# A change to a kernel

A Trainium2 kernel in raw Bass. Each change is traced through the code before it is run; then its result is given, and at the end why.

## The inputs

From the reference program:

~~~python
kernel_name = 'mk_vit_tower_d2_tok_img256_r4_281842'
~~~

The reference program's inputs, by name, type and shape:

~~~text
x: float32 [16, 64, 128, 64]
L0_tok_W: float32 [64, 1152]
L0_attn_qkv_w: float32 [192, 64]
L0_attn_qkv_b: float32 [192]
L0_attn_proj_w: float32 [64, 64]
L0_attn_proj_b: float32 [64]
L0_attn_bias_table: float32 [104]
L0_ffn_route_id: int32 [64]
L0_ffn_Wi: float32 [128, 64]
L0_ffn_bi: float32 [128]
L0_ffn_Wr: float32 [2, 16, 128, 128]
L0_ffn_br: float32 [2, 16, 128]
L0_ffn_Ws: float32 [2, 1, 128, 128]
L0_ffn_bs: float32 [2, 1, 128]
L0_ffn_Wo: float32 [64, 128]
L0_ffn_bo: float32 [64]
L1_attn_qkv_w: float32 [192, 64]
L1_attn_proj_w: float32 [64, 64]
L1_attn_proj_b: float32 [64]
L1_ffn_Wg: float32 [64, 8]
L1_ffn_bg: float32 [8]
L1_ffn_W1: float32 [8, 64, 128]
L1_ffn_b1: float32 [8, 128]
L1_ffn_W2: float32 [8, 128, 64]
L1_ffn_b2: float32 [8, 64]
~~~

## The kernel

This version passes the check below. Parts that the changes do not touch are left out, as marked.

~~~python
from contextlib import ExitStack
import concourse.bass as bass
from concourse import mybir
F32 = mybir.dt.float32
BF16 = mybir.dt.bfloat16
I32 = mybir.dt.int32
ALU = mybir.AluOpType
ACT = mybir.ActivationFunctionType
AX = mybir.AxisListType
B, C, T, V_LEN = 16, 64, 128, 64
N_TOK = 1024
P = 128
JT = N_TOK // P
H, HD = 8, 8
HID = 128
E = 8
G = 4
EPS = 1e-5
PARTS = 3
PROD = PARTS * PARTS * HD
WINDOW = 7
K_MAX = 96
K_NAT = 96
K_ALL = K_MAX + PARTS
UNITS = 16
HEAD_GROUPS = [(0, 1, 2, 3, 4, 5, 6, 7)]
ROWS_H = 0
HEADS = 4
SUPER = 32
SUPERS = 4
N_ACC = SUPERS // 2
LEAD = 14
TURN = 5
RING_USES = SUPER + 1
TILES = 8
ATTN = SUPERS * SUPER
DMA_QK = (PARTS + 1) * PARTS * 16
DMA_MAX = HEADS * 16
N_TILES = 2 * B * ATTN
SLOTS = 4
BATCH = 2 * SLOTS
M_ROW = 96
FAR = 2.0 ** 100
SIDE_BANKS = {
# ... lines 45 to 49 left out
    def __init__(self, k, c):
        self.k, self.c = k, c
    def __add__(self, n):
        return Lin(self.k + n.k, self.c + n.c) if isinstance(n, Lin) else Lin(self.k, self.c + n)
    __radd__ = __add__
    def __sub__(self, n):
        return self + (-n)
    def __mul__(self, n):
        return Lin(self.k * n, self.c * n)
    __rmul__ = __mul__
def side_parts(stages):
    for name, b, *more in stages:
        n = 8 if name == "CR" else max(len(SIDE_BANKS.get(name, ())), 1)
        for k in range(n):
            yield (name, b, k, k == n - 1, *more)
def buffer_of(a, b):
    if isinstance(b, int):
        if (a, b) == (0, 0):
            return 1
        if (a, b) == (1, B - 1):
            return 0
    return a
def loads_before(a, b):
    if isinstance(b, int):
        if (a, b) == (0, 0):
            return 0
        if (a, b) == (1, B - 1):
            return b
    return b - 1 if a == 0 else b + 1
def tiles_before_free(a, b):
    if a == 0:
        return 0 if isinstance(b, int) and b == 0 else (2 * b - 2) * ATTN
    return 2 * b * ATTN if isinstance(b, int) and b == B - 1 else (2 * b + 1) * ATTN
def side_schedule(r, f1, f2, f3, first=False, last=False):
    at = {n: [] for n in range(2 * ATTN)}
    def put(n, name, b, *more, every=2):
        for k, part in enumerate(side_parts([(name, b, *more)])):
            at[n + every * k].append(part)
    def middle_of(b, n):
        for dn, name, *more in ((0, "COMB"), (1, "CR"), (13, "PROJ", 0), (15, "LN1", "a"),
                                (21, "LN2", "a"), (22, "BO"), (30, "TR", "a"), (35, "H1"), (41, "L0"),
                                (47, "L1"), (53, "WO"), (56, "LN1", "1"), (62, "LN2", "1"),
                                (71, "TR", "1"), (77, "QK", 1), (83, "QV", 1)):
            put(n + dn, name, b, *more, every={"COMB": 4, "CR": 1}.get(name, 2))
    def short_middle_of(b, n):
        for dn, name, *more in ((0, "COMB"), (0, "CR"), (10, "PROJ", 0), (12, "LN1", "a"),
                                (15, "LN2", "a"), (15, "BO"), (21, "TR", "a"), (25, "H1"), (29, "L0"),
                                (33, "L1"), (37, "WO"), (39, "LN1", "1"), (42, "LN2", "1"),
                                (48, "TR", "1"), (52, "QK", 1), (56, "QV", 1), (58, "SCR", 1),
                                (59, "VC", 1), (62, "RL", 1)):
            put(n + dn, name, b, *more, every={"COMB": 4, "CR": 1}.get(name, 2))
# ... lines 101 to 186 left out
LOOP_FROM, LOOP_TO = 2, B - 2
def side_counts(side, before):
    found, now = {}, dict(before)
    steps = side if isinstance(side, dict) else {0: side}
    for s in sorted(steps):
        for n, (name, _, k, is_last, *_) in enumerate(steps[s]):
            found[s, n] = dict(now)
            if is_last:
                now[name] = now.get(name, 0) + 1
            if name in SIDE_BANKS:
                bank = f"bank{SIDE_BANKS[name][k]}"
                now[bank] = now.get(bank, 0) + 1
    return found, now
NAMES = ["LX", "TOKA", "TOKB", "TOKC", "LN1", "LN2", "TR", "QK", "QV", "SCR", "VC", "RL", "HO0", "HO1",
         "COMB", "CR", "ZK", "PROJ", "BO", "H1", "L0", "L1", "WO", "GATE", "RANK", "MT", "OUT", "WCL", "WCA",
         "bank0", "bank1", "FWA", "FWB"] + [f"FY{k}" for k in range(E + 1)]
def counted_phases():
    now, out = dict.fromkeys(NAMES, 0), []
    for phase in program_phases():
        side = phase[3]
# ... lines 207 to 214 left out
    return out
def super_of(kind, it, q):
    n = q // SUPERS
    if kind == "first":
        a, b = 0, n
    elif kind == "last":
        a, b = 1, B - 1 + n
    elif n == 0:
        a, b = 0, it + 1
    elif n == 1:
        a, b = 1, it
    else:
        a, b = (1, B - 1) if isinstance(it, int) and it == B - 2 else (0, it + 2)
    return a, b, q % 2, q % SUPERS // 2
def before_phase(kind, it):
    if kind == "first":
        return None
    if kind == "last":
        return 1, B - 2
    return (0, 0) if isinstance(it, int) and it == 0 else (1, it - 1)
def tower_kernel(nc, x, w_dft, dft, const, onehot, qk_w, v_w, pw, qk_scale, wi, routed, shared, wo, bo,
                 table, route, wg, w1, b2, w2, out):
    with ExitStack() as ctx:
        def sb(name, shape, dt=F32):
            return ctx.enter_context(nc.sbuf_tensor(name, shape, dt))
        def bank(name):
            return ctx.enter_context(nc.psum_tensor(name, [P, 512], F32))
        def sem(name):
            return ctx.enter_context(nc.semaphore(name))
        QA = [sb(f"q_rows{a}", [K_ALL, H, N_TOK], BF16) for a in (0, 1)]
        KA = [sb(f"k_rows{a}", [K_ALL, H, N_TOK], BF16) for a in (0, 1)]
        VZ = [sb(f"v_padded{a}", [P, JT, H, 32]) for a in (0, 1)]
        prob = sb("prob", [P, TILES, 512])
# ... lines 248 to 255 left out
        AB = sb("patch_halves", [P, N_TOK])
# ... lines 257 to 259 left out
        XT = sb("ln_rows", [P, N_TOK])
        QF = sb("qk_f32", [P, N_TOK])
        PT = sb("qk_parts", [P, PARTS, N_TOK], BF16)
        Vn = sb("v_natural", [P, JT, 64])
        rec = sb("reciprocals", [64, 512])
        OT = sb("attn_rows", [P, N_TOK])
        WC = sb("group_weights", [P, G, 2, HID + 1])
        WS = sb("shared_weights", [P, 2, HID + 1])
        HE = sb("hidden", [P, SLOTS, N_TOK])
# ... lines 269 to 274 left out
        CT = sb("const", [P, n_const])
        ident, every_head, head_up = CT[:, 0:P], CT[:, P:2 * P], CT[:, 2 * P:3 * P]
        w_low = prob[0:18, 4:8, :].rearrange("p (a b) c -> p a (b c)", a=2)
        at = 4 * P
        low, upp = CT[:, at:at + 64], CT[:, at + 64:at + 128]
# ... lines 280 to 284 left out
        WQK = [sb(f"w_qk{a}", [P, P]) for a in (0, 1)]
        WV = [sb(f"w_v{a}", [P, 64]) for a in (0, 1)]
        WP = [sb(f"w_proj{a}", [P, 64]) for a in (0, 1)]
        scl = sb("qk_scale", [P, 1])
        WI = sb("w_in", [P, HID])
        WO = sb("w_out", [P, 64])
        bob = sb("b_out", [P, 64])
        WG = sb("w_gate", [P, E])
# ... lines 293 to 298 left out
        scr = [nc.dram_tensor(f"q_scratch{a}", (PARTS, 64, N_TOK), BF16, kind="Internal").ap()
               for a in (0, 1)]
        scr_k = [nc.dram_tensor(f"k_scratch{a}", (H, PARTS, HD, N_TOK), BF16, kind="Internal").ap()
                 for a in (0, 1)]
        NAT = [bank("nat0"), bank("nat1"), bank("nat2")]
        ST = [bank("st0"), bank("st1")]
        ACC = bank("acc")
        SIDE = [bank("side0"), bank("side1")]
# ... lines 307 to 311 left out
        maxrow_in = [sem("maxrow_in0"), sem("maxrow_in1")]
        st_ready, exp_done, pv_done = sem("st_ready"), sem("exp_done"), sem("pv_done")
        acc_free = sem("acc_free")
        side_full = [sem("side_full0"), sem("side_full1")]
# ... lines 316 to 329 left out
        PHASES = counted_phases()
        block = ctx.enter_context(nc.Block())
        def counter(reg):
            def at(n):
                if isinstance(n, Lin):
                    if n.k:
                        assert n.k * LOOP_FROM + n.c > 0 and n.k > 0, (n.k, n.c)
                        return reg[0] * n.k + n.c
                    n = n.c
                return max(n, 0)
            return at
        def run_phases(eng, reg, body):
            for kind, it, n0, side, found in PHASES:
                if kind == "loop":
                    with eng.Fori(LOOP_FROM, LOOP_TO) as r:
                        reg[0] = r
                        body("pair", it, n0, side, found)
                else:
                    body(kind, it, n0, side, found)
        def over(n, d):
            return Lin(n.k // d, n.c // d) if isinstance(n, Lin) else n // d
        def n_tiles(kind):
            return 2 * ATTN if kind == "pair" else ATTN
        def vc_index(a, b):
            if a == 1:
                return 2 * b + 3 if isinstance(b, Lin) or b < B - 1 else 2 * b + 2
            return 2 * b if isinstance(b, Lin) or b > 0 else 1
        N_SET_DMA = [0]
        SET_DVE, SET_POOL, SET_PE, SET_ACT = 14, 9, 2, 0
        @block.sync
        def _(eng):
            reg = [None]
            at = counter(reg)
            def alone(_):
                eng.sem_inc(sp_passed, 1)
            n_dma = [0]
            def load(dst, src, done=s_dma):
                eng.dma_start(dst, src).then_inc(done, 16)
                n_dma[0] += 16 if done is s_dma else 0
            def load_x(b, half):
                item = x[b if isinstance(b, int) else reg[0] * b.k + b.c]
                for hh in range(2):
                    eng.dma_start(xt[64 * hh:64 * hh + 64, :, :],
                                  item.rearrange("c (m h j) v -> c m h (j v)", h=2, j=4)
                                  [:, 8 * half:8 * half + 8, hh]).then_inc(x_in, 16)
                if half == 0:
                    for hh in range(2):
                        eng.dma_start(xe[64 * hh:64 * hh + 64, :], item[:, T - 1, :]).then_inc(edge_in, 16)
            load(dftc[:, :], dft, s_dft)
            load(w_low, w_dft[:, 0:32].rearrange("f (a o) c -> f a (o c)", a=2), s_dft)
# ... lines 380 to 384 left out
            load(CT[:, 3 * P:n_const], const[:, 3 * P:n_const])
            load(prob[0:2 * WINDOW, 0:2, :], onehot.rearrange("r (a c) -> r a c", a=2))
            for c7 in range(WINDOW):
                load(T3[c7:c7 + 1, :], table[WINDOW - 1 - c7:2 * WINDOW - 1 - c7].unsqueeze(0))
# ... lines 389 to 416 left out
            eng.wait_ge(s_dma, n_dma[0])
            def max_dma(kind, it, n0, q, last=False):
                a, b, g, half = super_of(kind, it, q)
                v0 = over(n0, SUPER)
                turn = RING_USES * (v0 + q + 1) + (0 if last else TURN)
                alone(eng.wait_ge(nat_free, at(turn + 1)))
                for hh in range(HEADS):
                    eng.dma_start(QA[buffer_of(a, b)][K_MAX:K_ALL, HEADS * g + hh, half * 512:half * 512 + 512],
                                  mrow[4 * PARTS * hh:4 * PARTS * hh + 4 * PARTS, q % 2, :])\
                        .then_inc(maxrow_in[q % 2], 16)
            def side_stage(stage, n):
# ... lines 428 to 432 left out
                elif name == "SCR":
                    u = buffer_of(more[0], b)
                    alone(eng.wait_ge(split_p, at(3 * (n["SCR"] + 1))))
                    alone(eng.wait_ge(qk_in[u], at(DMA_QK * loads_before(more[0], b))))
# ... lines 437 to 439 left out
                elif name == "RL":
                    a = more[0]
                    u = buffer_of(a, b)
                    alone(eng.wait_ge(scr_out, at(16 * (1 + PARTS) * (n["RL"] + 1))))
                    alone(eng.wait_ge(st_ready, at(tiles_before_free(a, b))))
                    if a == 1 and isinstance(b, int) and b in (0, B - 1):
                        alone(eng.wait_ge(keys_clear, 1 if b == 0 else 2))
                    for i in range(PARTS):
# ... lines 448 to 461 left out
                elif name == "OUT":
                    item = b if isinstance(b, int) else reg[0] * b.k + b.c
                    alone(eng.wait_ge(out_ready, at(b + 1)))
                    eng.dma_start(out[item].rearrange("(p j) d -> p j d", j=JT), ot[:, :, :])\
                        .then_inc(out_dma, 16)
            def body(kind, it, n0, side, found):
                if kind == "serial":
                    for k, stage in enumerate(side):
                        side_stage(stage, found[0, k])
                    return
                if kind == "first":
                    max_dma(kind, it, n0, 0)
                for n in range(n_tiles(kind)):
                    ahead = n + SUPER + LEAD
                    if ahead % SUPER == TURN:
                        q = ahead // SUPER - 1
                        if kind != "last" or q < SUPERS:
                            max_dma(kind, it, n0, q, last=(kind == "last" and q == SUPERS - 1))
                    for k, stage in enumerate(side[n]):
                        side_stage(stage, found[n, k])
# ... lines 482 to 484 left out
        def _(eng):
# ... lines 486 to 488 left out
            for part, w in enumerate((w_low, HE[0:18, 0:2, :])):
                wv = w.rearrange("f a (o c) -> f a o c", c=64)
                for o in range(32):
                    for c in (0, 64):
                        mm = eng.matmul(SIDE[part][c:c + 64, o * 16:o * 16 + 16], wv[:, o // 16, o % 16, :],
                                        dftc[:, :], start=(o == 0), stop=True, skip_group_check=True)
                mm.then_inc(s_pe, 1)
            eng.wait_ge(s_dma, N_SET_DMA[0])
            for a in range(2):
                mm = eng.matmul(NAT[a][0:WINDOW, :], T3[:, :], prob[0:WINDOW, a, :], start=True, stop=True)
                mm.then_inc(s_pe, 1)
            eng.wait_ge(s_dve, SET_DVE)
            eng.wait_ge(s_pool, SET_POOL)
            eng.wait_ge(s_dma, N_SET_DMA[1])
            def side_bank(n, k, use=0, passed=None):
                eng.wait_ge(side_free[k], at(n[f"bank{k}"] + use))
                if passed is not None:
                    eng.sem_inc(passed, 1)
                return SIDE[k]
            def tok_block(n, dst, cols, rhs):
                for j in range(4):
                    mm = eng.matmul(dst[:, 0:cols], Wf[:, j, :, :].rearrange("p a o -> p (a o)"), rhs(j),
                                    start=(j == 0), stop=(j == 3))
                return mm
            def side_stage(stage, n, tile, slot):
                name, b, k, is_last, *more = stage
                if name in ("TOKA", "TOKB"):
                    half = name == "TOKB"
                    eng.wait_ge(x_in, at(32 * (2 * b + half + 1)))
                    if name == "TOKA" and k == 0:
                        eng.wait_ge(edge_in, at(32 * (b + 1)))
                        tok_block(n, side_bank(n, 1), 64, lambda j: xe[:, :]).then_inc(side_full[1], 1)
# ... lines 521 to 523 left out
                    for j in range(4):
                        mm = eng.matmul(bk[:, :], Wf[:, j, :, :].rearrange("p a o -> p (a o)"),
                                        xv[:, :, j, :], start=(j == 0), stop=(j == 3))
                    mm.then_inc(side_full[0], 1)
                elif name == "TOKC":
                    eng.wait_ge(ab_ready, at(3 * (b + 1)))
                    bk = side_bank(n, 0)
                    for j in range(JT):
                        mm = eng.matmul(bk[:, j * 64:j * 64 + 64], AB[:, j * P:j * P + P], fold,
                                        start=(j == 0), stop=True, skip_group_check=True)
                    mm.then_inc(side_full[0], 1)
                elif name == "TR":
                    eng.wait_ge(ln_p, at(6 * (n["TR"] + 1)))
                    eng.sem_inc(pe_passed, 1)
                    bk = side_bank(n, k, 0, pe_passed)
                    for j in range(4):
                        mm = eng.transpose(bk[0:64, j * P:j * P + P], xc[:, 4 * k + j, :], ident)
                    mm.then_inc(side_full[k], 1)
                elif name == "QK":
                    a = more[0]
                    eng.wait_ge(xt_ready, at(2 * n["TR"]))
                    bk = side_bank(n, k)
                    eng.matmul(bk[:, :], WQK[a][:, :], XT[:, k * 512:k * 512 + 512],
                               start=True, stop=True).then_inc(side_full[k], 1)
                elif name == "QV":
                    a = more[0]
                    bk = side_bank(n, 0)
                    for j in range(JT):
                        mm = eng.matmul(bk[:, j * 64:j * 64 + 64], XT[:, j * P:j * P + P], WV[a][:, :],
                                        start=(j == 0), stop=True, skip_group_check=True)
                    mm.then_inc(side_full[0], 1)
                elif name == "COMB":
                    eng.wait_ge(acc_free, at(N_ACC * (n["COMB"] + 1)))
                    bk = side_bank(n, k)
                    eng.matmul(bk[:, :], comb[:, :, :, :].rearrange("p a h d -> p (a h d)"),
                               acc_sb[:, k * 512:k * 512 + 512], start=True, stop=True)\
                        .then_inc(side_full[k], 1)
                elif name == "PROJ":
                    eng.wait_ge(tail_d, at(4 * (n["PROJ"] + 1)))
                    bk = side_bank(n, 0)
                    for j in range(JT):
                        mm = eng.matmul(bk[:, j * 64:j * 64 + 64], OT[:, j * P:j * P + P], WP[more[0]][:, :],
                                        start=(j == 0), stop=True, skip_group_check=True)
                    mm.then_inc(side_full[0], 1)
                elif name == "H1":
                    eng.wait_ge(xt_ready, at(2 * n["TR"]))
                    xg = XT[:, :].rearrange("p (j q) -> p j q", j=JT)
                    bk = side_bank(n, k)
                    for g in (2 * k, 2 * k + 1):
                        c = (g % 2) * 256
                        mm = eng.matmul(bk[:, c:c + 256], WI[:, :], xg[:, :, 32 * g:32 * g + 32],
                                        start=(g % 2 == 0), stop=True, skip_group_check=True)
                    mm.then_inc(side_full[k], 1)
                elif name in ("L0", "L1"):
                    ll = int(name[1])
# ... lines 579 to 581 left out
                    for g in (2 * k, 2 * k + 1):
                        c = (g % 2) * 256
                        mm = eng.matmul(bk[:, c:c + 256], WC[:, g, ll, 0:HID], HE[:, ll, g * 256:g * 256 + 256],
                                        start=(g % 2 == 0), stop=True, skip_group_check=True)
                    mm.then_inc(side_full[k], 1)
                elif name == "WO":
                    eng.wait_ge(hid_ready, at(6 * (b + 1)))
                    bk = side_bank(n, 0)
                    for j in range(JT):
                        mm = eng.matmul(bk[:, j * 64:j * 64 + 64], HE[:, 0, j * P:j * P + P], WO[:, :],
                                        start=(j == 0), stop=True, skip_group_check=True)
                    mm.then_inc(side_full[0], 1)
                elif name == "GATE":
                    eng.wait_ge(xt_ready, at(2 * n["TR"]))
                    bk = side_bank(n, 0)
                    for j in range(JT):
                        mm = eng.matmul(bk[:, j * E:j * E + E], XT[:, j * P:j * P + P], WG[:, :],
                                        start=(j == 0), stop=True, skip_group_check=True)
                    mm.then_inc(side_full[0], 1)
                elif name == "MT":
                    eng.wait_ge(gate_d, at(5 * (b + 1)))
                    eng.sem_inc(pe_passed, 1)
                    bk = side_bank(n, k, 0, pe_passed)
                    for j in range(4):
                        mm = eng.transpose(bk[0:2 * E, j * P:j * P + P], mask[:, 4 * k + j, :], ident)
                    mm.then_inc(side_full[k], 1)
                elif name in ("FWA", "FWB"):
                    batch = int(name == "FWB")
                    if batch == 0:
                        eng.wait_ge(mt_ready, at(2 * (b + 1)))
                    for j in range(BATCH):
# ... lines 613 to 616 left out
                        eng.matmul(ST[(slot + j) % 2][:, :],
                                   W1[:, SLOTS * batch + j // 2, :], XT[:, j % 2 * 512:j % 2 * 512 + 512],
                                   start=True, stop=True).then_inc(fw_ready, 1)
                elif name.startswith("FY"):
                    e = int(name[2:]) - 1
# ... lines 622 to 625 left out
                    for hf in range(2):
                        w, m = (B2[:, :], XT[:, hf * 512:hf * 512 + 512]) if e < 0 else \
                            (W2[:, e, :], HE[:, e % SLOTS, hf * 512:hf * 512 + 512])
                        mm = eng.matmul(SIDE[1][64 * hf:64 * hf + 64, :], w, m,
                                        start=(e < 0), stop=(e == E - 1), skip_group_check=True)
                    mm.then_inc(side_full[1] if e == E - 1 else fy_done, 1)
                elif name == "OUT":
                    eng.wait_ge(y_ready, at(b + 1))
                    eng.sem_inc(pe_passed, 1)
                    bk = side_bank(n, 0, 0, pe_passed)
                    for j in range(4):
                        mm = eng.transpose(bk[:, j * P:j * P + P], yacc[:, j * P:j * P + P], ident)
                    mm.then_inc(side_full[0], 1)
            def turn(n0, q, last=False):
                place = 0 if last else TURN
                v = over(n0, SUPER) + q
                eng.wait_ge(parts_ready, at(v))
                eng.wait_ge(nat_free, at(RING_USES * v + place - len(NAT) + 1))
                eng.matmul(NAT[place % len(NAT)][0:PARTS * 4 * HEADS, 0:P],
                           mpart[:, (q - 1) % 2, :, :, :].rearrange("p h i q -> p (h i q)"),
                           ident_b[:, :], start=True, stop=True).then_inc(nat_ready, 1)
            def nat(kind, it, n0, m):
                q, j = m // SUPER, m % SUPER
                a, b, g, half = super_of(kind, it, q)
                u = buffer_of(a, b)
                if q % SUPERS == 0 and j == 0:
                    eng.wait_ge(qk_in[u], at(DMA_QK * (loads_before(a, b) + 1)))
                place = j + (j >= TURN)
                eng.wait_ge(nat_free, at(RING_USES * (over(n0, SUPER) + q) + place - len(NAT) + 1))
                h, c, kh = HEADS * g + j // 8, half * 512 + j % 8 // 2 * P, j % 2
                eng.matmul(NAT[place % len(NAT)][:, :], QA[u][0:K_NAT, h, c:c + P],
                           KA[u][0:K_NAT, h, kh * 512:kh * 512 + 512], start=True, stop=True)\
                    .then_inc(nat_ready, 1)
            def hidden_out(side, found, n, back):
                for k, (name, b, *_) in enumerate(side.get(n, ())):
                    if name in ("FWA", "FWB"):
                        eng.wait_ge(he_ready, at(2 * BATCH * b + BATCH * (1 + (name == "FWB")) - back))
            def scores(kind, it, n0, n, side, found):
                q, i = n // SUPER, n % SUPER
                a, b, g, half = super_of(kind, it, q)
                u = buffer_of(a, b)
                if i == 0:
                    eng.wait_ge(maxrow_in[q % 2], at(DMA_MAX * (over(n0, 2 * SUPER) + q // 2 + 1)))
                eng.wait_ge(exp_done, at(n0 + n - 1))
                hidden_out(side, found, n, 1)
                hidden_out(side, found, n - 1, 0)
                t, h = i // HEADS, HEADS * g + i % HEADS
                eng.matmul(ST[n % 2][:, :], KA[u][0:K_ALL, h, t * P:t * P + P],
                           QA[u][0:K_ALL, h, half * 512:half * 512 + 512], start=True, stop=True)\
                    .then_inc(st_ready, 1)
            def pv(a, b, g, n0, first_tile):
                t = first_tile % SUPER // HEADS
                q = first_tile // SUPER
                if t == 0 and g == 0:
                    eng.wait_ge(acc_free, at(over(n0, 2 * SUPER) + q // 2))
                    if q % SUPERS == 0:
                        eng.wait_ge(vc_done, at(vc_index(a, b)))
                eng.wait_ge(exp_done, at(n0 + first_tile + HEADS))
                for hh in range(HEADS):
                    eng.matmul(ACC[32 * hh:32 * hh + 32, :], VZ[buffer_of(a, b)][:, t, HEADS * g + hh, :],
                               prob[:, (first_tile + hh) % TILES, :],
                               start=(t == 0 and g == 0), stop=(t == JT - 1 and g == 1),
                               skip_group_check=True)\
                        .then_inc(pv_done, 1)
            def body(kind, it, n0, side, found):
                if kind == "serial":
                    for k, stage in enumerate(side):
                        side_stage(stage, found[0, k], N_TILES, 0)
                    return
                if kind == "first":
                    for m in range(SUPER + LEAD):
                        if m % SUPER == TURN:
                            turn(n0, m // SUPER)
                        nat(kind, it, n0, m)
                for n in range(n_tiles(kind)):
                    for k, stage in enumerate(side[n]):
                        side_stage(stage, found[n, k], n0 + n, n)
                    ahead = n + SUPER + LEAD
                    q = ahead // SUPER
                    if ahead % SUPER == TURN and (kind != "last" or q <= SUPERS):
                        turn(n0, q, last=(kind == "last" and q == SUPERS))
                    if kind != "last" or q < SUPERS:
                        nat(kind, it, n0, ahead)
                    scores(kind, it, n0, n, side, found)
                    if n % HEADS == 1 and n > 1:
                        done = n - 1 - HEADS
                        a, b, g, _ = super_of(kind, it, done // SUPER)
                        pv(a, b, g, n0, done)
                    elif n == 1 and kind != "first":
                        pv(*before_phase(kind, it), 1, n0, -HEADS)
                if kind == "last":
                    a, b, g, _ = super_of(kind, it, SUPERS - 1)
                    pv(a, b, g, n0, ATTN - HEADS)
            run_phases(eng, reg, body)
        @block.scalar
        def _(eng):
            reg = [None]
            at = counter(reg)
            eng.wait_ge(s_dve, SET_DVE)
            eng.wait_ge(s_pool, SET_POOL)
            eng.wait_ge(s_dma, N_SET_DMA[1])
            def full(n, k, use=0):
                eng.wait_ge(side_full[k], at(n[f"bank{k}"] + use + 1))
                return SIDE[k]
            by_patch = AB[:, :].rearrange("p (j v n) -> p j v n", j=JT, n=2)
            def half_patches(bk, half):
                v = bk[:, :].rearrange("p (m v) -> p m v", m=8)
                eng.activation(by_patch[0:64, :, :, half], v[0:64], ACT.Copy)
                if half == 1:
                    eng.activation(by_patch[64:P, JT - 1, :, 0], v[64:P, 0, :], ACT.Copy)
                return eng.activation(by_patch[64:P, 0:JT - 1, :, half], v[64:P, 1:8, :], ACT.Copy)
            def side_stage(stage, n):
                name, b, k, is_last, *more = stage
                if name == "TOKA" and k == 0:
                    eng.wait_ge(h0n_ready, at(b))
                    bk = full(n, 1)
                    eng.activation(by_patch[64:P, JT - 1, :, 1], bk[64:P, 0:64], ACT.Copy)\
                        .then_inc(side_free[1], 1)
                    eng.wait_ge(side_free[1], at(n["bank1"] + 1))
                    eng.sem_inc(ab_ready, 1)
                elif name == "TOKA":
                    half_patches(full(n, 0), 0).then_inc(side_free[0], 1)
                    eng.wait_ge(side_free[0], at(n["bank0"] + 1))
                    eng.sem_inc(ab_ready, 1)
                    eng.sem_inc(x_used, 1)
                elif name == "TOKB":
# ... lines 752 to 778 left out
                    eng.wait_ge(side_free[k], at(n[f"bank{k}"] + 1))
                    eng.sem_inc(hid_ready, 1)
                    if is_last:
                        eng.sem_inc(xt_used, 1)
                elif name in ("L0", "L1"):
                    ll = int(name[1])
                    if ll == 0:
                        eng.wait_ge(wc_ready, at(b + 1))
                    bk = full(n, k)
                    for g in (2 * k, 2 * k + 1):
                        c = (g % 2) * 256
                        dst = HE[:, 1, g * 256:g * 256 + 256].rearrange("p (j q) -> p j q", j=JT) \
                            if ll == 0 else \
                            HE[:, 0, :].rearrange("p (j g q) -> p j g q", j=JT, g=G)[:, :, g, :]
                        ins = eng.activation(dst, bk[:, c:c + 256].rearrange("p (j q) -> p j q", j=JT),
                                             ACT.Relu, bias=WC[:, g, ll, HID:HID + 1])
                    ins.then_inc(side_free[k], 1)
                    eng.wait_ge(side_free[k], at(n[f"bank{k}"] + 1))
                    eng.sem_inc(hid_ready, 1)
                elif name == "MT":
                    bk = full(n, k)
                    eng.activation(XT[M_ROW:M_ROW + 2 * E, k * 512:k * 512 + 512], bk[0:2 * E, :], ACT.Copy)\
                        .then_inc(side_free[k], 1)
                    eng.wait_ge(side_free[k], at(n[f"bank{k}"] + 1))
                    eng.sem_inc(mt_ready, 1)
            def hidden(name, b, n, slot):
                batch = int(name == "FWB")
                if batch == 0:
                    eng.wait_ge(h1n_ready, at(n["WO"]))
                    eng.wait_ge(y_ready, at(b))
                else:
                    eng.wait_ge(fy_done, at(E * b + SLOTS + 1))
                for j in range(BATCH):
                    eng.wait_ge(fw_ready, at(2 * BATCH * b + BATCH * batch + j + 1))
                    eng.activation(HE[:, j // 2, j % 2 * 512:j % 2 * 512 + 512], ST[(slot + j) % 2][:, :],
                                   ACT.Gelu).then_inc(he_ready, 1)
                if batch == 1:
                    eng.wait_ge(he_ready, at(2 * BATCH * (b + 1)))
                    eng.sem_inc(xt_used, 1)
            def acc_out(half, n0, q):
                if q % SUPERS == 1:
                    eng.wait_ge(tail_d, at(4 * (over(n0, ATTN) + q // SUPERS)))
                eng.wait_ge(pv_done, at(n0 + SUPER * (q + 1)))
                eng.activation(acc_sb[:, half * 512:half * 512 + 512], ACC[:, :], ACT.Copy)\
                    .then_inc(acc_free, 1)
            def body(kind, it, n0, side, found):
                if kind == "serial":
                    for k, stage in enumerate(side):
                        if stage[0] in ("FWA", "FWB"):
                            hidden(stage[0], stage[1], found[0, k], 0)
                        side_stage(stage, found[0, k])
                    return
                for n in range(n_tiles(kind)):
                    for k, stage in enumerate(side[n]):
                        if stage[0] in ("FWA", "FWB"):
                            hidden(stage[0], stage[1], found[n, k], n)
                    eng.wait_ge(st_ready, at(n0 + n + 1))
                    eng.wait_ge(pv_done, at(n0 + n - TILES + 1))
                    eng.activation(prob[:, n % TILES, :], ST[n % 2][:, :], ACT.Exp).then_inc(exp_done, 1)
                    if n % (2 * SUPER) == 2:
                        q = n // SUPER - 1
                        if q >= 0:
                            acc_out(q % SUPERS // 2, n0, q)
                        elif kind != "first":
                            acc_out(1, n0, q)
                    for k, stage in enumerate(side[n]):
                        side_stage(stage, found[n, k])
                if kind == "last":
                    acc_out(1, n0, SUPERS - 1)
            run_phases(eng, reg, body)
        @block.vector
        def _(eng):
            reg = [None]
            at = counter(reg)
            done = [0]
            def step(ins):
                ins.then_inc(s_dve, 1)
                done[0] += 1
                eng.wait_ge(s_dve, done[0])
            step(eng.memset(XT[64:P, :], 0.0))
            for tile in (QA[0], KA[0]):
                ins = eng.memset(tile[64:K_ALL, :, :], 0.0)
            step(ins)
            step(eng.memset(KA[0][K_MAX:K_ALL, :, :], 1.0))
            eng.wait_ge(s_dma, N_SET_DMA[0])
            eng.wait_ge(s_pe, 2)
            for part in range(2):
                for hh in range(2):
                    src = SIDE[part][64 * hh:64 * hh + 64, :].rearrange("c (o a p) -> c a o p", a=2, p=8)
                    for a in range(2):
                        ins = eng.tensor_copy(
                            Wf[64 * hh:64 * hh + 64, :, a, 32 * part:32 * part + 32].rearrange("c j o -> c o j"),
                            src[:, a, :, 4 * hh:4 * hh + 4])
            step(ins)
            eng.tensor_copy(h0c[0:2 * WINDOW, :, :].rearrange("p j c -> p (j c)").bitcast(BF16),
                            prob[0:2 * WINDOW, 0:2, :].rearrange("p a c -> p (a c)"))
            step(eng.tensor_copy(ident_b[:, :], ident))
            step(eng.memset(comb[:, :, :, :], 0.0))
            strips = [m.rearrange("p (a h d) -> p a h d", a=2, h=H) for m in (every_head, head_up)]
            for c in range(HEADS):
                rows = slice(32 * c, 32 * c + 32)
                for g in range(2):
                    h = HEADS * g + c
                    eng.tensor_copy(comb[rows, :, h, :], strips[g][rows, :, h, :])
            for e in range(E):
# ... lines 884 to 903 left out
            def full(n, k, use=0):
                eng.wait_ge(side_full[k], at(n[f"bank{k}"] + use + 1))
                return SIDE[k]
            def nat3(bk):
                return bk[:, :].rearrange("p (j c) -> p j c", j=JT)
# ... lines 909 to 1006 left out
            def rows_out(n0, q, last=False):
                place = 0 if last else TURN
                use = RING_USES * (over(n0, SUPER) + q) + place
                eng.wait_ge(maxrow_in[(q - 1) % 2], at(DMA_MAX * (over(n0, 2 * SUPER) + (q - 1) // 2)))
                eng.wait_ge(nat_ready, at(use + 1))
                eng.tensor_copy(mrow[:, (q - 1) % 2, :], NAT[place % len(NAT)][0:PARTS * 4 * HEADS, 0:P])\
                    .then_inc(nat_free, 1)
            def reduce_tile(n0, m):
                q, j = m // SUPER, m % SUPER
                place = j + (j >= TURN)
                eng.wait_ge(nat_ready, at(RING_USES * (over(n0, SUPER) + q) + place + 1))
                if j == 0:
                    eng.wait_ge(negm_ready, at(over(n0, SUPER) + q - 1))
                eng.tensor_reduce(mx[:, q % 2, j // 8, j % 8 // 2, j % 2:j % 2 + 1], NAT[place % len(NAT)][:, :],
                                  AX.X, ALU.max).then_inc(nat_free, 1)
            def super_max(n0, q):
                v = over(n0, SUPER) + q
                eng.wait_ge(nat_free, at(RING_USES * (v + 1)))
                eng.wait_ge(parts_ready, at(v - 1))
                eng.tensor_reduce(neg_max[:, q % 2, :, :], mx[:, q % 2, :, :, :], AX.X, ALU.max, negate=True)\
                    .then_inc(negm_ready, 1)
            def body(kind, it, n0, side, found):
                if kind == "serial":
                    for k, stage in enumerate(side):
                        side_stage(stage, found[0, k])
                    return
                if kind == "first":
                    for m in range(SUPER + LEAD):
                        if m % SUPER == TURN:
                            rows_out(n0, m // SUPER)
                        reduce_tile(n0, m)
                        if m % SUPER == SUPER - 1:
                            super_max(n0, m // SUPER)
                for n in range(n_tiles(kind)):
                    ahead = n + SUPER + LEAD
                    q = ahead // SUPER
                    if ahead % SUPER == TURN and (kind != "last" or q <= SUPERS):
                        rows_out(n0, q, last=(kind == "last" and q == SUPERS))
                    if kind != "last" or q < SUPERS:
                        reduce_tile(n0, ahead)
                        if ahead % SUPER == SUPER - 1:
                            super_max(n0, q)
                    for k, stage in enumerate(side[n]):
                        side_stage(stage, found[n, k])
            run_phases(eng, reg, body)
        @block.gpsimd
        def _(eng):
            reg = [None]
            at = counter(reg)
            def alone(_):
                eng.sem_inc(pool_passed, 1)
            n_set = [0]
            def clear(ap, value=0.0):
                eng.memset(ap, value).then_inc(s_pool, 1)
                n_set[0] += 1
                eng.wait_ge(s_pool, n_set[0])
# ... lines 1063 to 1065 left out
            for a in (0, 1):
                clear(VZ[a][:, :, :, :])
            clear(OT[64:P, :])
            eng.wait_ge(s_dve, 1)
            clear(XT[64:65, :], 1.0)
            clear(OT[64:65, :], 1.0)
            for a in (0, 1):
                for g in range(2):
                    ins = eng.memset(VZ[a][:, :, HEADS * g:HEADS * g + HEADS, 16 * g + HD:16 * g + HD + 1], 1.0)
            ins.then_inc(s_pool, 1)
            eng.wait_ge(s_pool, SET_POOL)
            eng.wait_ge(s_dma, N_SET_DMA[1])
            def wide(col):
                return ln_s[:, col, :].unsqueeze(2).to_broadcast([P, JT, 64])
            def side_stage(stage, n):
                name, b, _, is_last, *more = stage
                if not is_last:
                    return
                if name == "LN1":
                    src = {"0": h0n, "a": h0c, "1": h1n, "m": h1c}[more[0]]
                    k6 = 6 * n["LN1"]
                    alone(eng.wait_ge(ln_d, at(2 * n["LN1"] + 1)))
                    alone(eng.wait_ge(xt_ready, at(2 * n["LN1"])))
                    alone(eng.wait_ge(gate_d, at(5 * n["RANK"])))
                    eng.tensor_scalar(ln_s[:, 1, :], ln_s[:, 0, :], 1.0 / 64, 0.0, ALU.mult, ALU.add)\
                        .then_inc(ln_p, 1)
                    alone(eng.wait_ge(ln_p, at(k6 + 1)))
                    eng.tensor_tensor(xc[:, :, :], src[:, :, :], wide(1), ALU.subtract).then_inc(ln_p, 1)
                    alone(eng.wait_ge(ln_p, at(k6 + 2)))
                    eng.tensor_tensor(sq[:, :, :], xc[:, :, :], xc[:, :, :], ALU.mult).then_inc(ln_p, 1)
                elif name == "LN2":
                    k6 = 6 * n["LN2"]
                    alone(eng.wait_ge(ln_d, at(2 * n["LN2"] + 2)))
                    eng.tensor_scalar(ln_s[:, 3, :], ln_s[:, 2, :], 1.0 / 64, EPS, ALU.mult, ALU.add)\
                        .then_inc(ln_p, 1)
                    alone(eng.wait_ge(ln_p, at(k6 + 4)))
                    eng.tensor_tensor(ln_s[:, 4, :], ln_s[:, 3, :], half_pow, ALU.pow).then_inc(ln_p, 1)
                    alone(eng.wait_ge(ln_p, at(k6 + 5)))
                    eng.tensor_tensor(xc[:, :, :], xc[:, :, :], wide(4), ALU.mult).then_inc(ln_p, 1)
                elif name == "QK":
                    q = n["QK"]
                    alone(eng.wait_ge(qk_act, at(4 * (q + 1))))
                    eng.tensor_tensor(QF[:, :], QF[:, :], PT[:, 0, :], ALU.subtract).then_inc(split_p, 1)
                    alone(eng.wait_ge(split_p, at(3 * q + 1)))
                    eng.tensor_scalar(PT[:, 1, :], QF[:, :], 1.0, 0.0, ALU.mult, ALU.add).then_inc(split_p, 1)
                    alone(eng.wait_ge(split_p, at(3 * q + 2)))
                    eng.tensor_tensor(PT[:, 2, :], QF[:, :], PT[:, 1, :], ALU.subtract).then_inc(split_p, 1)
                elif name == "VC":
                    a = more[0]
                    alone(eng.wait_ge(vn_ready, at(n["VC"] + 1)))
                    alone(eng.wait_ge(pv_done, at(tiles_before_free(a, b))))
                    for g in range(2):
                        heads = slice(HEADS * g, HEADS * g + HEADS)
                        ins = eng.tensor_copy(VZ[buffer_of(a, b)][:, :, heads, 16 * g:16 * g + HD],
                                              Vn[:, :, :].rearrange("p j (h d) -> p j h d", d=HD)[:, :, heads, :])
                    ins.then_inc(vc_done, 1)
                elif name == "HO0":
                    alone(eng.wait_ge(h1n_ready, at(b)))
                    alone(eng.wait_ge(h0n_ready, at(b + 1)))
                    eng.tensor_copy(h0c[:, :, :], h0n[:, :, :]).then_inc(ho0, 1)
                elif name == "HO1":
                    alone(eng.wait_ge(out_ready, at(b)))
                    alone(eng.wait_ge(h1n_ready, at(b + 1)))
                    eng.tensor_copy(h1c[:, :, :], h1n[:, :, :]).then_inc(ho1, 1)
                elif name == "BO":
                    eng.tensor_tensor(h0c[:, :, :], h0c[:, :, :],
                                      bob[:, :].unsqueeze(1).to_broadcast([P, JT, 64]), ALU.add)\
                        .then_inc(bo_done, 1)
                elif name == "WCA":
                    alone(eng.wait_ge(wc_in, at(16 * G * (b + 1))))
                    for g in range(G):
                        ins = eng.tensor_tensor(WC[:, g, :, :], WC[:, g, :, :], WS[:, :, :], ALU.add)
                    ins.then_inc(wc_ready, 1)
                elif name == "GATE":
                    for m, (tile, tri) in enumerate(((xc, low), (sq, upp))):
                        alone(eng.wait_ge(gate_d, at(5 * b + 2 + m)))
                        eng.tensor_tensor(tile[:, :, :], tile[:, :, :],
                                          tri.unsqueeze(1).to_broadcast([P, JT, 64]), ALU.mult)\
                            .then_inc(gate_p, 1)
                    alone(eng.wait_ge(gate_p, at(3 * b + 2)))
                    eng.tensor_tensor(xc[:, :, :], xc[:, :, :], sq[:, :, :], ALU.add).then_inc(gate_p, 1)
            def split_max(n0, q):
                v = over(n0, SUPER) + q
                alone(eng.wait_ge(negm_ready, at(v + 1)))
                alone(eng.wait_ge(nat_ready, at(RING_USES * (v - 1) + TURN + 1)))
                p, nm, rs = mpart[:, q % 2], neg_max[:, q % 2, :, :], mres[:, q % 2, :, :]
                eng.tensor_scalar(p[:, :, 0, :], nm, 1.0, 0.0, ALU.mult, ALU.add).then_inc(mchain, 1)
                alone(eng.wait_ge(mchain, at(3 * v + 1)))
                eng.tensor_tensor(rs, nm, p[:, :, 0, :], ALU.subtract).then_inc(mchain, 1)
                alone(eng.wait_ge(mchain, at(3 * v + 2)))
                eng.tensor_scalar(p[:, :, 1, :], rs, 1.0, 0.0, ALU.mult, ALU.add).then_inc(mchain, 1)
                alone(eng.wait_ge(mchain, at(3 * v + 3)))
                eng.tensor_tensor(p[:, :, 2, :], rs, p[:, :, 1, :], ALU.subtract).then_inc(parts_ready, 1)
            def body(kind, it, n0, side, found):
                if kind == "serial":
                    for k, stage in enumerate(side):
                        side_stage(stage, found[0, k])
                    return
                if kind == "first":
                    split_max(n0, 0)
                for n in range(n_tiles(kind)):
                    ahead = n + SUPER + LEAD
                    q = ahead // SUPER
                    if ahead % SUPER == SUPER - 1 and (kind != "last" or q < SUPERS):
                        split_max(n0, q)
                    for k, stage in enumerate(side[n]):
                        side_stage(stage, found[n, k])
            run_phases(eng, reg, body)
def kernel(**inputs):
# ... lines 1175 to 1180 left out
    def rows(*parts, n=P):
        m = np.concatenate([np.asarray(p, f).reshape(-1, p.shape[-1]) for p in parts])
        return np.concatenate([m, np.zeros((n - m.shape[0], m.shape[1]), f)])
# ... lines 1184 to 1204 left out
    arrays["const"] = np.concatenate(
        [eye, *comb, np.tile(low, (P, 1)), np.tile(upp, (P, 1)), eye[:, 0:64] + eye[:, 64:128],
# ... lines 1207 to 1230 left out
    aps = {k: nc.dram_tensor(f"in_{k}", v.shape, _mybir.dt.from_np(v.dtype), kind="ExternalInput").ap()
           for k, v in arrays.items()}
    result = nc.dram_tensor("out_h", (B, N_TOK, 64), F32, kind="ExternalOutput").ap()
# ... lines 1234 to 1237 left out
~~~

## The check

Each version is built for the chip and then run in the instruction-level simulator with its race detector on. The run must end, and the outputs must be finite and agree with the reference within bounds. A version can fail by a data race, a semaphore race, a deadlock, NaN or inf, wrong values, a read of memory that it has not written, or a refusal by the build. The simulator fills memory that was never written with NaN and refuses most reads of bytes that still belong to an earlier tile.

## Change 1, to the kernel above

~~~diff
--- before.py
+++ after.py
@@ -682,11 +682,11 @@
                         eng.wait_ge(vc_done, at(vc_index(a, b)))
                 eng.wait_ge(exp_done, at(n0 + first_tile + HEADS))
                 for hh in range(HEADS):
-                    eng.matmul(ACC[32 * hh:32 * hh + 32, :], VZ[buffer_of(a, b)][:, t, HEADS * g + hh, :],
-                               prob[:, (first_tile + hh) % TILES, :],
-                               start=(t == 0 and g == 0), stop=(t == JT - 1 and g == 1),
-                               skip_group_check=True)\
-                        .then_inc(pv_done, 1)
+                    mm = eng.matmul(ACC[32 * hh:32 * hh + 32, :], VZ[buffer_of(a, b)][:, t, HEADS * g + hh, :],
+                                    prob[:, (first_tile + hh) % TILES, :],
+                                    start=(t == 0 and g == 0), stop=(t == JT - 1 and g == 1),
+                                    skip_group_check=True)
+                mm.then_inc(pv_done, 1)
             def body(kind, it, n0, side, found):
                 if kind == "serial":
                     for k, stage in enumerate(side):
@@ -704,9 +704,13 @@
                     q = ahead // SUPER
                     if ahead % SUPER == TURN and (kind != "last" or q <= SUPERS):
                         turn(n0, q, last=(kind == "last" and q == SUPERS))
+                    scores_first = n % HEADS >= 2
+                    if scores_first:
+                        scores(kind, it, n0, n, side, found)
                     if kind != "last" or q < SUPERS:
                         nat(kind, it, n0, ahead)
-                    scores(kind, it, n0, n, side, found)
+                    if not scores_first:
+                        scores(kind, it, n0, n, side, found)
                     if n % HEADS == 1 and n > 1:
                         done = n - 1 - HEADS
                         a, b, g, _ = super_of(kind, it, done // SUPER)
@@ -818,7 +822,7 @@
             def acc_out(half, n0, q):
                 if q % SUPERS == 1:
                     eng.wait_ge(tail_d, at(4 * (over(n0, ATTN) + q // SUPERS)))
-                eng.wait_ge(pv_done, at(n0 + SUPER * (q + 1)))
+                eng.wait_ge(pv_done, at(over(n0 + SUPER * (q + 1), HEADS)))
                 eng.activation(acc_sb[:, half * 512:half * 512 + 512], ACC[:, :], ACT.Copy)\
                     .then_inc(acc_free, 1)
             def body(kind, it, n0, side, found):
@@ -833,7 +837,8 @@
                         if stage[0] in ("FWA", "FWB"):
                             hidden(stage[0], stage[1], found[n, k], n)
                     eng.wait_ge(st_ready, at(n0 + n + 1))
-                    eng.wait_ge(pv_done, at(n0 + n - TILES + 1))
+                    if n % HEADS == 0:
+                        eng.wait_ge(pv_done, at(over(n0 + n - HEADS, HEADS)))
                     eng.activation(prob[:, n % TILES, :], ST[n % 2][:, :], ACT.Exp).then_inc(exp_done, 1)
                     if n % (2 * SUPER) == 2:
                         q = n // SUPER - 1
@@ -1113,7 +1118,7 @@
                 elif name == "VC":
                     a = more[0]
                     alone(eng.wait_ge(vn_ready, at(n["VC"] + 1)))
-                    alone(eng.wait_ge(pv_done, at(tiles_before_free(a, b))))
+                    alone(eng.wait_ge(pv_done, at(over(tiles_before_free(a, b), HEADS))))
                     for g in range(2):
                         heads = slice(HEADS * g, HEADS * g + HEADS)
                         ins = eng.tensor_copy(VZ[buffer_of(a, b)][:, :, heads, 16 * g:16 * g + HD],
~~~

### Trace

1. Hunks, in the diff's order.
- `pv` on PE: four matmuls into `ACC` now give one `pv_done` increment, on the last of them.
- PE `body`: for `n % 4` of 2 or 3, `scores` (writes `ST[n%2]`) is issued before `nat` (writes a `NAT` bank).
- `acc_out` on ACT: threshold `over(n0 + SUPER*(q+1), HEADS)`.
- ACT `body`: the `pv_done` wait is kept only for `n % 4 == 0`, with threshold `over(n0+n-4, 4)`. It guards `prob[:, n%8]`.
- Pool `VC`: threshold `over(tiles_before_free, 4)`. It guards `VZ`.

2. Does one increment cover four matmuls? The four write `ACC` strips 0, 32, 64 and 96 and are issued in order. The Trainium skill (TensorE: Matmul & The Clock Gate) states that MATMULs start and complete in program order, column tiles included, and that a single increment on the last tile's MATMUL is sound. The increment sits on the matmul itself, not on a nop. `mm` is bound in every trip since `HEADS` is 4. The operands, `start` and `stop` are the same as before, so accumulation does not change: `ACC` strips are in different quadrants, and each has one start at t=0, g=0.

3. Are the new units consistent? Each `pv` covers tiles `first_tile` to `first_tile+3`, so after group f the count is (n0+f)/4+1. Every `n0` is a multiple of 128: first 0, then 128, then 256 more per pair, as the printed uses `over(n0, ATTN)` require. The calls are at n=5, 9, ..., 125 with `done` 0, 4, ..., 120, and in a pair they go on to n=253 with `done` 248. At n=1 of the next phase `-HEADS` supplies the remaining group, and the last phase adds `ATTN - HEADS` after the loop. No group is skipped or counted twice.

4. Does `exp` overwrite `prob` too early?
- n=0, n0=0: -4//4=-1 and `at` clamps it to 0. n=4: 0. Slots 0..7 are fresh at this point apart from setup data.
- n=8: threshold 1, so group 0..3 is done and slots 0..3 may be written. n=9, 10 and 11 write slots 1..3 behind the same wait on the same in-order ACT queue. Their old tiles 1..3 are in that group.
- n=12: threshold 2, group 4..7.
- Middle, n0=128, n=0: threshold 31, so tiles up to 123 are done. Slots 0..3 last held tiles 120..123. n=4: threshold 32, tiles up to 127, slots 4..7.
- Last tile n=127 falls under the wait at n=124, threshold (n0+120)/4, which covers tiles n0+116..n0+119. These are the old occupants of slots 4..7. No tile is left uncovered.

5. Can that stricter group wait deadlock? exp(8) needs pv(0), issued at PE n=5 after scores(5), which needs `exp_done` 4, and pv(0) itself needs 4. In general exp(n) needs the group issued at PE n-3, before scores(n), which exp(n) needs anyway. At a boundary, exp(4) needs the pv of n=1, which waits for `exp_done` n0 only. No cycle.

6. `acc_out`: at n=2 in a pair, q=-1, threshold n0/4, met by the pv issued at n=1. At n=66, q=1, threshold (n0+64)/4, met by the pv at n=65 with done=60. At n=130, q=3 asks for (n0+128)/4, met at n=129. In the last phase the final call asks for (n0+128)/4, met by the trailing pv. The read of `ACC` follows the last matmul, and the next start at `t == 0 and g == 0` still waits on `acc_free`: at n=5 after the copy of n=2.

7. `Lin` arithmetic: `n0 + n - HEADS` uses `__add__` and `__sub__`; `over` floors both k and c. k=256 becomes 64 and c is a multiple of 4, so the division is exact. The assertion `n.k * LOOP_FROM + n.c > 0` with k=64 keeps its sign. `tiles_before_free` gives (2b-2)*128, (2b+1)*128 or 2b*128, all divisible by 4; with b=it+1 the first is 256*it, which becomes 64*it. `over` is defined in the enclosing function, so Pool and ACT both see it.

8. `VC`: the threshold equals all groups of the earlier users of the `VZ` buffer, and completion of the last matmul implies the earlier ones by step 2. The same tiles are required as before, only in groups. `RL` waits on `st_ready`, whose increments stay one per tile.

9. The reorder. `scores(n)` still waits `exp_done >= n0+n-1`, so `ST[n%2]` has been read by exp(n-2). The `i == 0` wait on `maxrow_in` occurs only at n%32=0, which keeps the old order. `turn` fires at n%32=23 and stays before both. `nat_ready` numbering depends only on the order of `nat` and `turn`, which holds. `st_ready` numbering is kept as well. Bank rotation of `NAT` is unaffected.

10. Does the reorder make a cycle? DVE at iteration m reduces tile m+46 before its side stages, so those now need scores(m), hence exp(m-2), instead of exp(m-3). Could exp(m-2) need DVE side work at m? ACT stages before it sit at m-3 or earlier. `acc_out` after exp(66) needs `tail_d` of the tail whose accumulator copy was at n=2; for exp(67) to be held up by DVE, that tail would have to sit at m≥69, but `COMB` and `CR` follow the copy of n=2 within about fifteen tiles.

11. `hidden_out` in `scores(n)` waits for `hidden` at n, which needs `h1n_ready` at the `WO` count and `y_ready` at b. If a DVE stage giving these sat at the same n, with n%4≥2, DVE would wait for the later `nat` and a cycle would close. The `WO` count takes in only `WO` stages placed before this one, at an earlier n or earlier in the same tile's list, and `y_ready` at b belongs to the previous item, so both likely lie at earlier n. The exact positions are left out in `side_schedule`; the counting printed in `side_counts` puts them earlier in the order of the stages.

12. Lost implied order: scores(n) no longer follows the `nat_free` wait of nat(n), so ACT knows DVE's progress one tile less. Printed ACT stages carry explicit waits (`h0n_ready`, `wc_ready`, `tail_d`). ACT and DVE lines are partly left out, and a further `pv_done` user there would matter, but none is printed. QA and KA: the nats of an item run 46 tiles before its scores, so `RL` behind `st_ready` still follows them.

13. Weighing: no printed fault. The riskiest new access is exp at n%4=1..3 writing `prob` without its own wait, closed by `if n % HEADS == 0` with threshold (n0+n-4)/4 and ACT's strict order. Residual risk is in left-out waits. The forecast is a pass.

Verdict before the run: it passes the check (chance of passing: 88 in 100).

### Result

The version passed the check. It also gave the right result on a Trainium2 chip.

## Why change 1 passed

A near version deadlocked:

~~~text
DeadlockException: Deadlock detected!
simulate(): machine quiescent with 21 timeline(s) still parked — deadlock:
  core 0 I-243: parked on SemWait { wait: SyncWait { sync_type: semaphore, id: 107, ant_name: Some("nat_free"), wait_mode: sem_ge_imm, wait_value: Some(138), wait_reg: None }, receive_overhead_ns: 0 }
  core 0 I-29954: parked on SemWait { wait: SyncWait { sync_type: semaphore, id: 116, ant_name: Some("pv_done"), wait_mode: sem_ge_imm, wait_value: Some(64), wait_reg: None }, receive_overhead_ns: 8 }
[cut]
~~~

From that version to this one:

~~~diff
--- before.py
+++ after.py
@@ -823,5 +823,5 @@
                 if q % SUPERS == 1:
                     eng.wait_ge(tail_d, at(4 * (over(n0, ATTN) + q // SUPERS)))
-                eng.wait_ge(pv_done, at(n0 + SUPER * (q + 1)))
+                eng.wait_ge(pv_done, at(over(n0 + SUPER * (q + 1), HEADS)))
                 eng.activation(acc_sb[:, half * 512:half * 512 + 512], ACC[:, :], ACT.Copy)\
                     .then_inc(acc_free, 1)
~~~

The weak point is the unit of `pv_done`. After `mm.then_inc(pv_done, 1)` the semaphore counts groups of four matmuls, so every waiter has to divide by `HEADS`. In `acc_out` that is `at(over(n0 + SUPER * (q + 1), HEADS))`.

The near version differs only there: it waits for `n0 + SUPER * (q + 1)`. Its first call is in the first phase at n=66, with q=1 and n0=0, so it asks for 64. This is the message's `pv_done` wait value 64. The `pv` at n=65 handles tiles 60 to 63 and brings the count to 16. ACT parks before exp(67), leaving `exp_done` at 67. `scores` at n=69 needs 68, and the next `pv` is issued after it, so 16 is final. The divided threshold is exactly 16.

The `nat_free` wait for 138 is likely SP's `max_dma` with q=3: 33·4+5+1. It is a consequence, since PE stops at n=69 and no longer feeds `NAT`. The message names no engine.

The deciding rule, that a wait must use the unit its increments count, comes from the code. That one increment on the last matmul covers all four comes from the skill page on TensorE: matmuls complete in program order. The chip run of the passing version agrees.

The trace in hindsight. The forecast was right. Step 6 decided it: it recounted `acc_out` at n=2, 66 and 130 and at the end of the last phase, in groups. Its n=66 case, `(n0+64)/4` met by "the pv at n=65 with done=60", is where the near version parks. Steps 2 to 4 and 8 close the completion order and the other two waiters.

One sentence of step 10 is false as written: "ACT stages before it sit at m-3 or earlier" leaves out `hidden`, which ACT runs before the exp of its own tile, so one at m-2 also precedes exp(m-2). The step's conclusion, no cycle, still holds by the result. Step 4 runs only to n=127. A pair goes on to n=255, where the wait at n=252 asks for (n0+248)/4 and covers the old tiles n0+244 to n0+247.

Steps 10, 11 and 12 rested partly on left-out schedule and stage lines. The result settles their doubts about a cycle from issuing `scores` before `nat` and about an unseen `pv_done` user.

To carry over. When several increments of a semaphore are merged into one on the last matmul of a group, list every wait on that semaphore and recount each threshold in groups at its first call. Check also that the instruction issuing the needed group does not itself sit behind the waiter.
